# A change to a kernel

A Trainium2 kernel in Tile. Each change is traced through the code before it is run; then its result is given, and at the end why.

## The inputs

From the reference program:

~~~python
kernel_name = 'mk_cond_seq_d4_seqx_r4_36b2bd'
~~~

The reference program's inputs, by name, type and shape:

~~~text
x: float32 [64, 64, 256]
cond_256: float32 [64, 64]
L0_cond_norm_w: float32 [256, 64]
L0_cond_up_w: float32 [2048, 256]
L0_cond_down_w: float32 [256, 1024]
L1_cond_attn_gamma_w: float32 [256, 64]
L1_cond_attn_beta_w: float32 [256, 64]
L1_cond_W_q: float32 [256, 256]
L1_cond_W_k: float32 [256, 256]
L1_cond_W_v: float32 [256, 256]
L1_cond_W_o: float32 [256, 256]
L1_cond_attn_alpha_w: float32 [256, 64]
L1_cond_ffn_gamma_w: float32 [256, 64]
L1_cond_ffn_beta_w: float32 [256, 64]
L1_cond_gate_w: float32 [1024, 256]
L1_cond_hidden_w: float32 [1024, 256]
L1_cond_out_w: float32 [256, 1024]
L1_cond_out_b: float32 [256]
L1_cond_ffn_alpha_w: float32 [256, 64]
L2_cond_weight: float32 [256]
L2_cond_bias: float32 [256]
L2_cond_lin_w: float32 [256, 64]
L2_cond_lin_b: float32 [256]
L3_cond_Wd: float32 [128, 256]
L3_cond_bd: float32 [128]
L3_cond_Wu: float32 [256, 128]
L3_cond_bu: float32 [256]
L3_cond_Wdd: float32 [32768, 64]
L3_cond_bdd: float32 [32768]
L3_cond_Wdu: float32 [32768, 64]
L3_cond_bdu: float32 [32768]
~~~

## The kernel

This version passes the check below. Parts that the changes do not touch are left out, as marked.

~~~python
from contextlib import ExitStack
import concourse.bass as bass
import concourse.tile as tile
from concourse import mybir
from concourse.masks import make_identity
from concourse._compat import with_exitstack
F32 = mybir.dt.float32
F32R = mybir.dt.float32r
BF16 = mybir.dt.bfloat16
AF = mybir.ActivationFunctionType
ALU = mybir.AluOpType
AX = mybir.AxisListType
PSUM = bass.MemoryType.PSUM
DRAM = bass.MemoryType.DRAM
P = 128
NB = 64
L = 64
D = 256
NTOK = NB * L
T = 512
NBLK = NTOK // T
BB = T // L
TT = T // P
FF = 1024
BN = 128
X1 = 5
MAGIC = 12582912.0
V_NORM, V_AG, V_AB, V_AA, V_FG, V_FB, V_FA, V_LIN = range(8)
@with_exitstack
def tile_kernel(ctx: ExitStack, tc, xT, x, condT, cw, upT, downT, qkvT, woT, ghT, outT_w,
                vecs, rows, g1, g2, gb, out):
    nc = tc.nc
    const = ctx.enter_context(tc.tile_pool(name="const", bufs=1))
    wts = ctx.enter_context(tc.tile_pool(name="wts", bufs=1))
    main = ctx.enter_context(tc.tile_pool(name="main", bufs=1))
    dram = ctx.enter_context(tc.tile_pool(name="dram", bufs=1, space=DRAM))
    x1d = dram.tile([NTOK, D], F32, name="x1d")
    x2d = dram.tile([NTOK, D], F32, name="x2d")
    alphad = dram.tile([3, NB, D], F32, name="alphad")
    s1d = dram.tile([2, NB, 128, BN], F32, name="s1d")
    s2d = dram.tile([2, NB, 64, D], F32, name="s2d")
    pools = {}
    side = ExitStack()
    pools["kv"] = side.enter_context(tc.tile_pool(name="kv", bufs=1, side="right"))
    phase = ExitStack()
    pools["a"] = phase.enter_context(tc.tile_pool(name="a", bufs=1))
    pools["ps"] = phase.enter_context(tc.tile_pool(name="psa", bufs=1, space=PSUM))
    pools["tags"] = dict(mm=8)
    uid = [0]
    def bank(tag):
        uid[0] += 1
        tags = pools["tags"]
        if tag not in tags:
            tag = "mm"
        return pools["ps"].tile([P, 512], F32, tag=tag, bufs=tags[tag], name=f"{tag}_{uid[0]}")
    def banks(tag, n):
        uid[0] += 1
        return pools["ps"].tile([P, n, 512], F32, tag=tag, bufs=pools["tags"][tag], name=f"{tag}_{uid[0]}")
    def block(name):
        return main.tile([P, TT, D], F32, tag="x1", bufs=X1, name=name)
    def tok(ap, i):
        return ap[i * T:(i + 1) * T, :].rearrange("(t p) d -> p t d", p=P)
    def mm3(out, l, r, first, last):
        nc.tensor.matmul(out, lhsT=l[0], rhs=r[0], start=first, stop=False)
        nc.tensor.matmul(out, lhsT=l[0], rhs=r[1], start=False, stop=False)
        nc.tensor.matmul(out, lhsT=l[1], rhs=r[0], start=False, stop=last)
    def b3(ap):
        return ap.rearrange("p (b l) -> p b l", l=L)
    E = mybir.EngineType
# ... lines 70 to 72 left out
    ident = const.tile([P, P], F32, name="ident")
    make_identity(nc, ident)
    nhalf = const.tile([P, TT], F32, name="nhalf")
    nc.gpsimd.memset(nhalf, -0.5)
    ct = const.tile([P, NB], F32, name="ct")
    cwn = main.tile([64, D], F32, tag="st", bufs=2, name="cwn")
    nc.sync.dma_start(out=ct[0:64], in_=condT)
    nc.scalar.dma_start(out=cwn, in_=cw[:, V_NORM, :])
    gl = pools["a"].tile([P, NB], F32, name="gl")
    cv = const.tile([P, 8, 2, NB], F32, name="cv")
    vc = const.tile([P, 7, 2], F32, name="vc")
    w2 = const.tile([P, 2], F32, name="w2")
    par = const.tile([P, 2], F32, name="par")
    def bc(v, c, i, bs=slice(0, BB)):
        n = bs.stop - bs.start
        return cv[:, v, c, i * BB + bs.start:i * BB + bs.stop].unsqueeze(2).broadcast_to([P, n, L])
    def cond_vector(cwv, pb, o=0):
        for c in range(2):
            nc.tensor.matmul(pb[:, o + c * NB:o + (c + 1) * NB], lhsT=cwv[:, c * P:(c + 1) * P], rhs=ct[0:64],
                             start=True, stop=True)
        return pb[:, o:o + 2 * NB].rearrange("p (c b) -> p c b", c=2)
    def cond_norm():
        nc.vector.tensor_scalar(cv[:, V_NORM], cond_vector(cwn, bank("mm")), 1.0, None, ALU.add)
    crest = {}
    def cond_load():
        nc.sync.dma_start(out=vc, in_=vecs)
        bo = crest["bo"] = pools["a"].tile([NB, D], F32, name="bo")
        nc.sync.dma_start(out=bo, in_=rows[0:1, :].broadcast_to([NB, D]))
        cwt = crest["w"] = pools["kv"].tile([P, TT, 2, 8, 32], F32, tag="vb", bufs=2, name="cwt")[:, :2].rearrange("p a e h d -> p (a e) (h d)")
        nc.gpsimd.tensor_copy(cwt[:, 0, 0:1], gl[:, 0:1])
        nc.sync.dma_start(out=cwt[0:64], in_=cw[:, 1:5, :])
        nc.sync.dma_start(out=cwt[64:128, 0:3], in_=cw[:, 5:8, :])
    def cond_rest():
        part = const.tile([P, 1], mybir.dt.int32, name="part")
        nc.gpsimd.iota(part, pattern=[[0, 1]], base=0, channel_multiplier=1)
        pbit = const.tile([P, 1], mybir.dt.int32, name="pbit")
        nc.vector.tensor_scalar(pbit, part, 16, None, ALU.bitwise_and)
        pf = const.tile([P, 1], F32, name="pf")
        nc.vector.tensor_copy(pf, pbit)
        nc.vector.tensor_scalar(par[:, 1:2], pf, 1.0 / 16.0, None, ALU.mult)
        nc.vector.tensor_scalar(par[:, 0:1], pf, -1.0 / 16.0, 1.0, ALU.mult, ALU.add)
        nc.vector.tensor_tensor(w2, vc[:, 1, :], vc[:, 1, :], ALU.mult)
        bo = crest["bo"]
        al = main.tile([NB, 3, D], F32, tag="xn", bufs=1, name="al")
        pbs = [bank("mm") for _ in range(4)]
        cwt = crest["w"]
        for k in range(4):
            for c in range(2):
                for h in range(2 if k < 3 else 1):
                    hs = slice(64 * h, 64 * h + 64)
                    nc.tensor.matmul(pbs[h][:, (2 * k + c) * NB:(2 * k + c + 1) * NB],
                                     lhsT=cwt[hs, k, c * P:(c + 1) * P], rhs=ct[hs], start=True, stop=True)
        for h, k in ((0, V_AA - 1), (1, V_FA - 5)):
            hs = slice(64 * h, 64 * h + 64)
            nc.tensor.matmul(pbs[2 + h][:NB, :D], lhsT=ct[hs], rhs=cwt[hs, k], start=True, stop=True)
        src = [pb.rearrange("p (v c b) -> p v c b", c=2, b=NB) for pb in pbs[:2]]
        nc.vector.tensor_copy(cv[:, 1:5], src[0])
        nc.vector.tensor_copy(cv[:, 5:7], src[1][:, 0:2])
        for h in range(2):
            nc.vector.tensor_copy(al[:, h], pbs[2 + h][:NB, :D])
        th = main.tile([P, 2, NB], F32, tag="st", bufs=2, name="th")
        for c in range(2):
            nc.scalar.activation(th[:, c], src[1][:, 2, c], AF.Tanh, bias=vc[:, 3, c:c + 1])
        nc.vector.tensor_tensor(al[:, 2], al[:, 1], bo, ALU.mult)
        nc.gpsimd.dma_start(out=alphad.rearrange("v b d -> b v d"), in_=al)
        for c in range(2):
            nc.vector.tensor_scalar(th[:, c], th[:, c], vc[:, 2, c:c + 1], vc[:, 1, c:c + 1], ALU.add, ALU.mult)
            nc.vector.tensor_scalar(cv[:, V_LIN, c], th[:, c], vc[:, 2, c:c + 1], None, ALU.add)
    class Splitter:
        def __init__(self, eng, *jobs):
            self.eng = eng
            self.todo = [(hi, lo, src.rearrange("(c p) n -> p c n", p=P), c, slice(j, j + step))
                         for hi, lo, src, kc, n, step in jobs for c in range(kc) for j in range(0, n, step)]
            self.there = []
        def load(self):
            if self.todo:
                hi, lo, v, c, js = self.todo.pop(0)
                uid[0] += 1
                st = main.tile([P, 512], F32, tag="st", bufs=2, name=f"st{uid[0]}")[:, :js.stop - js.start]
                nc.sync.dma_start(out=st, in_=v[:, c, js])
                self.there.append((hi[:, c, js], lo[:, c, js], st))
        def turn(self):
            if self.there:
                hi, lo, st = self.there.pop(0)
                nc.scalar.copy(hi, st)
                self.eng.tensor_tensor(lo, st, hi.bitcast(F32), ALU.subtract)
            self.load()
    def two(pool, name, kc, n):
        return [pool.tile([P, kc, n], F32R, name=f"{name}{k}") for k in range(2)]
    qkv = two(wts, "qkv", 2, 3 * D)
    wo = two(wts, "wo", 2, D)
    def rsqrt(ss, scale, eps, name, n=TT):
        ms = main.tile([P, TT], F32, tag="ms", bufs=2, name=f"ms_{name}")
        nc.gpsimd.tensor_scalar(ms[:, :n], ss, scale, eps, ALU.mult, ALU.add)
        rs = main.tile([P, TT], F32, tag="rs", bufs=2, name=f"rs_{name}")
        nc.gpsimd.tensor_tensor(rs[:, :n], ms[:, :n], nhalf[:, :n], ALU.pow)
        return rs
    def rms(xb, name):
        ss = main.tile([P, TT], F32, tag="ss", bufs=2, name=f"ss{name}")
        for t in range(TT):
            junk = main.tile([P, D], F32, tag="junk", bufs=1, name=f"junk{name}_{t}")
            nc.scalar.activation(junk, xb[:, t], AF.Square, accum_out=ss[:, t:t + 1])
        return rsqrt(ss, 1.0 / D, 1e-6, name)
    def parts(name):
        return [main.tile([P, 2, T], F32R, tag=k, bufs=2, name=f"{k}{name}") for k in ("xh", "xl")]
    def split(hl, c, xs, eng=None):
        nc.scalar.copy(hl[0][:, c], xs)
        (eng or nc.vector).tensor_tensor(hl[1][:, c], xs, hl[0][:, c].bitcast(F32), ALU.subtract)
    def norm_tm(xb, rs, name, scalar=False):
        xn = main.tile([P, TT, D], F32, tag="xn", bufs=1, name=f"xn{name}")
        for t in range(TT):
            if scalar:
                nc.scalar.activation(xn[:, t], xb[:, t], AF.Copy, scale=rs[:, t:t + 1])
            else:
                nc.vector.tensor_scalar(xn[:, t], xb[:, t], rs[:, t:t + 1], None, ALU.mult)
        return xn, parts(name)
    def norm_turn(xn, hl, i, c, vg, vb):
        pt = bank("mm")
        for t in range(TT):
            nc.tensor.transpose(pt[:, t * P:(t + 1) * P], xn[:, t, c * P:(c + 1) * P], ident)
        uid[0] += 1
        xg = main.tile([P, T], F32, tag="xg", bufs=2, name=f"xg{uid[0]}")
        nc.vector.tensor_tensor(b3(xg), b3(pt), bc(vg, c, i), ALU.mult)
        nc.gpsimd.tensor_tensor(b3(xg), b3(xg), bc(vb, c, i), ALU.add)
        return lambda: split(hl, c, xg, nc.gpsimd)
    def norm_fm(*args):
        norm_turn(*args)()
    def load_rows(which, tag, i):
        at = pools["bc"].tile([P, TT, D], F32, tag=tag, bufs=1, name=f"rows{which}_{i}")
        for h in range(2):
            src = alphad[which, i * BB:(i + 1) * BB, :].rearrange("(t h) d -> h t d", h=2)[h:h + 1]
            nc.sync.dma_start(out=at[h * 64:(h + 1) * 64], in_=src.broadcast_to([64, TT, D]))
        return at
    GC = 512
    gen_left = [(g, sd, k) for g, sd in ((g1, s1d), (g2, s2d)) for k in range(16384 // (2 * GC))]
    gen_loaded, gen_made, gen_staged, gen_halves, gen_count = [], [], [], [], [0]
    def gen_load(after=None):
        if gen_left:
            g, sd, k = gen_left.pop(0)
            ks = slice(k * 2 * GC, (k + 1) * 2 * GC)
            uid[0] += 1
            gt = pools["a"].tile([P, 2 * GC], F32, tag="gt", bufs=4, name=f"gt{uid[0]}")
            if after is not None:
                nc.gpsimd.tensor_copy(gt[:, 0:1], after)
            nc.sync.dma_start(out=gt, in_=g[:, ks])
            gen_loaded.append((gt, sd.rearrange("s b x y -> b s (x y)")[:, :, ks]))
    def gen_make():
        if gen_loaded:
            gt, dst = gen_loaded.pop(0)
            pb = [bank("gen") for _ in range(2)]
            for s, c in ((0, 0), (1, 1), (0, 1), (1, 0)):
                h = slice(s * 64, (s + 1) * 64)
                nc.tensor.matmul(pb[s][c * 64:(c + 1) * 64], lhsT=gl[h], rhs=gt[h, c * GC:(c + 1) * GC],
                                 start=True, stop=True, tile_position=(64 * s, 64 * c))
            gen_made.append((pb, dst))
    def gen_stage():
        if gen_made:
            pb, dst = gen_made.pop(0)
            uid[0] += 1
            k = gen_count[0]
            gen_count[0] += 1
            if k == 0:
                gen_halves.append(pools["kv"].tile([P, 2, 2, GC], F32, tag="kb", bufs=2, name="stgs"))
            stg = pools["kv"].tile([P, 2, GC], F32, tag="qf", bufs=2, name=f"stg{k}") if k % 2 else gen_halves[0][:, k // 2 % 2]
            for s in range(2):
                nc.scalar.copy(stg[:, s], pb[s])
            gen_staged.append((stg, dst))
    def gen_store():
        if gen_staged:
            stg, dst = gen_staged.pop(0)
            for c in range(2):
                nc.gpsimd.dma_start(out=dst[:, :, c * GC:(c + 1) * GC], in_=stg[c * 64:(c + 1) * 64])
    def l0(hooks):
        pool = pools["a"]
        up = two(pool, "up", 2, 2 * FF)
        wq = pool.tile([P, 8, D], BF16, name="wq")
        sa = const.tile([P, 2], F32, name="sa")
        sb = const.tile([P, 4], F32, name="sb")
        wm = sb[:, 1:2]
        blk, til = {}, {}
        ups, xfs = {}, {}
        def load_up(j, queue, chunks=slice(0, 2)):
            if j not in ups:
                ups[j] = main.tile([P, 2, 512], F32, tag="x1", bufs=X1, name=f"upst{j}")
            queue.dma_start(out=ups[j][:, chunks],
                            in_=upT.rearrange("(c p) n -> p c n", p=P)[:, chunks, j * 512:(j + 1) * 512])
        def half_hi(j, c):
            nc.scalar.copy(up[0][:, c, j * 512:(j + 1) * 512], ups[j][:, c])
        def half_lo(j, c):
            js = slice(j * 512, (j + 1) * 512)
            nc.vector.tensor_tensor(up[1][:, c, js], ups[j][:, c], up[0][:, c, js].bitcast(F32), ALU.subtract)
        def ternary_load():
            wd = pools["kv"].tile([P, 8, D], F32, tag="kb", bufs=2, name="wd")
            til["wd"] = [wd[:, 4 * j:4 * j + 4] for j in range(2)]
            for j in range(2):
                nc.gpsimd.tensor_copy(wd[:, 4 * j, 0:1], ups[3][:, j, 0:1])
            for j in range(2):
                nc.sync.dma_start(out=til["wd"][j], in_=downT.rearrange("(f p) d -> p f d", p=P)[:, 4 * j:4 * j + 4, :])
        def ternary():
            for j in range(2):
                wj = main.tile([P, 4, D], F32, tag="xn", bufs=1, name=f"wj{j}")
                nc.scalar.activation(wj, til["wd"][j], AF.Abs, accum_out=sa[:, j:j + 1])
        def ternary_rest():
            wd, ones = til.pop("wd"), til.pop("ones")
            pb = bank("mm")
            nc.tensor.matmul(pb[:, 0:2], lhsT=ones, rhs=sa, start=True, stop=True)
            nc.vector.tensor_reduce(sb[:, 0:1], pb[:, 0:2], AX.X, ALU.add)
            nc.vector.tensor_scalar(sb[:, 1:2], sb[:, 0:1], 1.0 / (FF * D), 1e-5, ALU.mult, ALU.max)
            nc.vector.reciprocal(sb[:, 2:3], sb[:, 1:2])
            for j in range(2):
                wj = main.tile([P, 4, D], F32, tag="xn", bufs=1, name=f"wk{j}")
                nc.vector.tensor_scalar(wj, wd[j], sb[:, 2:3], MAGIC, ALU.mult, ALU.add)
                nc.vector.tensor_scalar(wj, wj, -MAGIC, 1.0, ALU.add, ALU.min)
                nc.vector.tensor_scalar(wq[:, 4 * j:4 * j + 4, :], wj, -1.0, None, ALU.max)
        def prep_load(i):
            xf = pool.tile([P, 2, T], F32, tag="xf", bufs=1, name=f"xf{i}")
            xt = None if i == 0 else block(f"xt{i}")
            xfs[i] = xf
            blk[i] = [xt, None, parts(f"l0_{i}"), None]
            src = xT.rearrange("(c p) t -> p c t", p=P)[:, :, i * T:(i + 1) * T]
            if i == 0:
                nc.sync.dma_start(out=xf[:, :, :T // 2], in_=src[:, :, :T // 2])
            else:
                nc.sync.dma_start(out=xf, in_=src)
                nc.sync.dma_start(out=xt, in_=tok(x, i))
        def rest_load():
            xf = xfs[0]
            ups[3] = main.tile([P, 2, 512], F32, tag="x1", bufs=X1, name="upst3")
            ups[1] = main.tile([P, 2, 512], F32, tag="x1", bufs=X1, name="upst1")
            xt = blk[0][0] = block("xt0")
            nc.gpsimd.tensor_copy(ups[3][0:64, 0, 0:1], cwn[:, 0:1])
            load_up(3, nc.sync)
            load_up(1, nc.sync)
            nc.sync.dma_start(out=xt, in_=tok(x, 0))
            nc.sync.dma_start(out=xf[:, :, T // 2:], in_=xT.rearrange("(c p) t -> p c t", p=P)[:, :, T // 2:T])
            nc.sync.dma_start(out=ct[64:128], in_=condT)
        def prep_parts(i, bs=slice(0, BB)):
            xf, hl = xfs[i], blk[i][2]
            ts = slice(bs.start * L, bs.stop * L)
            xss = []
            for c in range(2):
                xs = main.tile([P, T], F32, tag="xg", bufs=2, name=f"xs{i}_{c}_{bs.start}")[:, ts]
                nc.vector.tensor_tensor(b3(xs), b3(xf[:, c, ts]), bc(V_NORM, c, i, bs), ALU.mult)
                xss.append(xs)
            for c in range(2):
                yield
                nc.scalar.copy(hl[0][:, c, ts], xss[c])
                nc.vector.tensor_tensor(hl[1][:, c, ts], xss[c], hl[0][:, c, ts].bitcast(F32), ALU.subtract)
        def prep_scale(i):
            blk[i][1] = rms(blk[i][0], f"l0_{i}")
        def first(tiles):
            for n in tiles:
                til[n] = pool.tile([P, FF], F32, tag="h", bufs=2, name=f"h{n}")
                til[n, 0] = bank("up"), bank("up")
            for k, off in enumerate((FF, 0)):
                o = slice(off, off + 512)
                for c in range(2):
                    for x, w in ((0, 0), (0, 1), (1, 0)):
                        for n in tiles:
                            ts = slice(n % TT * P, (n % TT + 1) * P)
                            nc.tensor.matmul(til[n, 0][k], lhsT=blk[n // TT][2][x][:, c, ts], rhs=up[w][:, c, o],
                                             start=c + x + w == 0, stop=c + x == 2)
        def upper(n, ch, part=None):
            i, t = divmod(n, TT)
            xt, rs, (xh, xl), _ = blk[i]
            ts = slice(t * P, (t + 1) * P)
            if ch == 0 and part is None:
                til[n] = pool.tile([P, FF], F32, tag="h", bufs=2, name=f"h{n}")
            h = til[n]
            if part is None:
                til[n, ch] = pg, pv = bank("up"), bank("up")
                for dst, off in ((pg, FF), (pv, 0)):
                    o = slice(off + ch * 512, off + (ch + 1) * 512)
                    for c in range(2):
                        mm3(dst, (xh[:, c, ts], xl[:, c, ts]), (up[0][:, c, o], up[1][:, c, o]), c == 0, c == 1)
            pg, pv = til.pop((n, ch))
            g = pool.tile([P, 512], F32, tag="g", bufs=2, name=f"g{n}_{ch}")
            nc.scalar.activation(g, pg, AF.Gelu, scale=rs[:, t:t + 1])
            nc.vector.scalar_tensor_tensor(h[:, ch * 512:(ch + 1) * 512], pv, rs[:, t:t + 1], g,
                                           ALU.mult, ALU.mult)
        def quant(n):
            h = til[n]
            am = pool.tile([P, 4], F32, tag="am", bufs=6, name=f"am{n}")
            nc.vector.tensor_reduce(am[:, 0:1], h, AX.X, ALU.max, apply_absolute_value=True)
            nc.vector.tensor_scalar(am[:, 1:2], am[:, 0:1], 1e-5, 1.0 / 127.0, ALU.max, ALU.mult)
            nc.vector.reciprocal(am[:, 2:3], am[:, 1:2])
            nc.vector.tensor_scalar(h, h, am[:, 2:3], MAGIC, ALU.mult, ALU.add)
            q = pool.tile([P, FF], BF16, tag="q", bufs=3, name=f"q{n}")
            nc.vector.tensor_scalar(q, h, -MAGIC, 127.0, ALU.add, ALU.min)
            qt = pool.tile([P, 8, P], BF16, tag="qt", bufs=5, name=f"qt{n}")
            nc.sync.dma_start_transpose(out=qt, in_=q)
            til[n] = (am, qt)
        def lower(n):
            i, t = divmod(n, TT)
            am, qt = til.pop(n)
            if t == 0 and i > 0:
                blk[i][3] = block(f"x1_{i}")
            xt, x1 = blk[i][0], blk[i][3]
            nc.vector.tensor_scalar(am[:, 3:4], am[:, 1:2], wm, None, ALU.mult)
            py = bank("mm")
            for f in range(8):
                nc.tensor.matmul(py[:, :D], lhsT=qt[:, f, :], rhs=wq[:, f, :], start=f == 0, stop=f == 7)
            nc.vector.scalar_tensor_tensor(x1[:, t], py[:, :D], am[:, 3:4], xt[:, t], ALU.mult, ALU.add)
            if t == TT - 1:
                nc.gpsimd.dma_start(out=tok(x1d, i), in_=x1)
                del blk[i]
        def warm(n):
            pb = bank("mm")
            for _ in range(n):
                nc.tensor.transpose(pb[:, :P], ident, ident)
        for c in range(2):
            load_up(2, nc.scalar, slice(c, c + 1))
        prep_load(0)
        til["ones"] = pool.tile([P, P], F32, name="ones")
        nc.scalar.activation(sa, nhalf[:, 0:2], AF.Gelu)
        nc.gpsimd.memset(til["ones"], 1.0)
        for c in range(2):
            load_up(0, nc.scalar, slice(c, c + 1))
        rest_load()
        warm(12)
        half_hi(2, 0)
        cond_norm()
        warm(10)
        for c, _ in enumerate(prep_parts(0, slice(0, BB // 2))):
            if c == 1:
                half_hi(2, 1)
            half_lo(2, c)
        for c in range(2):
            half_hi(0, c)
            half_lo(0, c)
        first((0, 1))
        for j in (3, 1):
            for c in range(2):
                half_hi(j, c)
                half_lo(j, c)
        prep_scale(0)
        for _ in prep_parts(0, slice(BB // 2, BB)):
            pass
        upper(0, 0, "rest")
        upper(1, 0, "rest")
        nc.vector.tensor_scalar(gl, ct, 0.1, None, ALU.mult)
        ordered.close()
        ordered.enter_context(tc.manual_schedule(engines=engines))
        N = NBLK * TT
        visits = (5, 8, 11, 15, 18, 22, 25, 29)
        for n in range(N + 2):
            if n < N:
                if n > 1:
                    upper(n, 0)
                if n == 0:
                    ternary_load()
                if n in visits:
                    for _ in range(4):
                        gen_make()
                        gen_stage()
                for _ in range(0 if n == 4 else 2 if n in visits and (n + 3 in visits or n == visits[-1]) else 1):
                    gen_load(blk[0][0][:, n, 0:1] if n < 4 else None)
                    gen_store()
                upper(n, 1)
                if n == 1:
                    ternary()
                    blk[0][3] = block("x1_0")
                if n == 2:
                    ternary_rest()
                if n % TT == 0 and n // TT + 1 < NBLK:
                    prep_load(n // TT + 1)
                if n % TT == 1 and n // TT + 1 < NBLK:
                    for _ in prep_parts(n // TT + 1):
                        pass
                if n % TT == 2 and n // TT + 1 < NBLK:
                    prep_scale(n // TT + 1)
            if n == N - 1:
                quant(n)
            for hook in hooks.get(n, ()):
                hook()
            if n < N - 1:
                quant(n)
            if n > 3:
                for k in range({4: 0, N + 1: N - 1}.get(n, n - 3), {N: N - 1, N + 1: N}.get(n, n - 2)):
                    lower(k)
    ablk, units = {}, {}
    def a_start(i):
        a_load(i)
        a_begin(i)
        a_scale(i)
    def a_load(i):
        x1 = block(f"ax1_{i}")
        nc.sync.dma_start(out=x1, in_=tok(x1d, i))
        ablk[i] = dict(x1=x1)
    def a_begin(i):
        ablk[i]["rs"] = rms(ablk[i]["x1"], f"a{i}")
    def a_scale(i):
        ablk[i]["n"] = norm_tm(ablk[i]["x1"], ablk[i]["rs"], f"a{i}")
    def a_norm(i, c):
        norm_fm(*ablk[i]["n"], i, c, V_AG, V_AB)
    def a_val(i, tp):
        kv, vx = pools["kv"], pools["vx"]
        xh, xl = ablk[i]["n"][1]
        pv = bank("mm")
        for u in range(2):
            ts = slice((2 * tp + u) * P, (2 * tp + u + 1) * P)
            for c in range(2):
                mm3(pv[:, u * D:(u + 1) * D], (xh[:, c, ts], xl[:, c, ts]),
                    (qkv[0][:, c, 2 * D:], qkv[1][:, c, 2 * D:]), c == 0, c == 1)
        for e in range(2):
            nc.scalar.copy(vx[:, 2 * tp:2 * tp + 2, e, :, e * 16:(e + 1) * 16],
                           pv.rearrange("p (u e h d) -> p u e h d", u=2, e=2, d=16)[:, :, e])
        if tp == 0:
            return
        vb = kv.tile([P, TT, 2, 8, 32], F32, tag="vb", bufs=2, name=f"vb{i}")
        for e in range(2):
            for h in range(2):
                nc.sync.dma_start(out=vb[e * 64:(e + 1) * 64, :, h], in_=vx[h * 64:(h + 1) * 64, :, e])
        ablk[i]["vb"] = vb
        ablk[i]["qf"] = kv.tile([P, 2, T], F32, tag="qf", bufs=2, name=f"qf{i}")
        ablk[i]["kb"] = kv.tile([P, 2, BB, 2, L], F32, tag="kb", bufs=2, name=f"kb{i}")
    def a_qk(i, m, which):
        xh, xl = ablk[i]["n"][1]
        dst = bank("mm")
        o = slice(which * D + m * P, which * D + (m + 1) * P)
        for c in range(2):
            mm3(dst, (qkv[0][:, c, o], qkv[1][:, c, o]), (xh[:, c], xl[:, c]), c == 0, c == 1)
        if which == 0:
            nc.scalar.copy(ablk[i]["qf"][:, m], dst)
        else:
            for e in range(2):
                nc.scalar.activation(ablk[i]["kb"][:, m, :, e, :], b3(dst), AF.Copy, scale=par[:, e:e + 1])
    def a_ahead(i, k):
        [lambda: a_norm(i, 0), lambda: a_norm(i, 1), lambda: a_val(i, 0), lambda: a_val(i, 1),
         lambda: a_qk(i, 0, 1), lambda: a_qk(i, 0, 0), lambda: a_qk(i, 1, 1), lambda: a_qk(i, 1, 0)][k]()
    def a_score(w):
# ... lines 504 to 507 left out
        for u in range(2):
            for m in range(2):
                for j in range(4):
                    js = slice(32 * j, 32 * (j + 1))
                    for h in range(2):
                        b = 4 * tp + 2 * u + h
# ... lines 514 to 517 left out
        units[w] = dict(pS=pS, ex=[], pts=[], mx=pool.tile([P, 2, 32], F32, tag="mx", bufs=2, name=f"mx{w}"))
    def a_shift(w, e):
        pool, U = pools["b"], units[w]
        sv = U["pS"][:, 2 * e:2 * e + 2].rearrange("p j (a l) -> p (j a) l", l=L)
        ms = U["mx"][:, 0, 16 * e:16 * e + 16]
        nc.vector.tensor_reduce(ms, sv, AX.X, ALU.max)
        ex = pool.tile([P, 16, L], F32, tag="ex2", bufs=2, name=f"ex{w}_{e}")
        nc.vector.tensor_tensor(ex, sv, ms.unsqueeze(2).broadcast_to([P, 16, L]), ALU.subtract)
        U["ex"].append(ex)
    def a_exp(w, e):
        ex = units[w]["ex"][e]
        nc.scalar.activation(ex, ex, AF.Exp, scale=0.25)
    def a_sum(w, e):
        pool, U = pools["b"], units[w]
        nc.vector.tensor_reduce(U["mx"][:, 1, 16 * e:16 * e + 16], U["ex"][e], AX.X, ALU.add)
    def a_recip(w):
        pool, U = pools["b"], units[w]
        rz = U["rz"] = pool.tile([P, 4, 4, 2], F32, tag="rz", bufs=2, name=f"rz{w}")
        nc.vector.reciprocal(rz, U["mx"][:, 1].rearrange("p (j a h) -> p a j h", j=4, h=2))
    def a_rows(w):
        rp = units[w]["rp"] = pools["b"].tile([P, 32, 16], F32, tag="rp", bufs=1, name=f"rp{w}")
        nc.scalar.copy(rp, units[w]["rz"].rearrange("p a j h -> p (a j h)").unsqueeze(2).broadcast_to([P, 32, 16]))
    def a_turn(w, e):
        U = units[w]
        pv = U["ex"][e].rearrange("p (b h) l -> p b (h l)", h=2)
        pt = pools["b"].tile([P, 2, 512], F32, tag="pts", bufs=2, name=f"pts{w}_{e}")
        for k in range(2):
# ... lines 545 to 547 left out
            if w % 2 == 1 and k == 1:
                nc.vector.tensor_copy(pt[:, k], pT)
            else:
                nc.scalar.copy(pt[:, k], pT)
        U["pts"].append(pt)
    def a_weigh(w):
        i, tp = w // 2, w % 2
        pool = pools["b"]
        U = units.pop(w)
# ... lines 557 to 566 left out
        of = pool.tile([P, 512], F32, tag="of", bufs=1, name=f"of{w}")
        nc.scalar.copy(of, po)
        pr = bank("mm")
        for a in range(4):
            nc.tensor.transpose(pr[:, a * P:(a + 1) * P], rp[:, 8 * a:8 * a + 8].rearrange("p h d -> p (h d)"), ident)
        nc.vector.tensor_tensor(of, of, pr, ALU.mult)
        units[w, "f"] = of
    def a_parts(w):
        pool = pools["b"]
        of = units.pop((w, "f"))
        oh = pool.tile([P, 512], F32R, tag="oh", bufs=3, name=f"oh{w}")
        ol = pool.tile([P, 512], F32R, tag="ol", bufs=3, name=f"ol{w}")
        nc.scalar.copy(oh, of)
        (nc.vector if w == 2 * NBLK - 1 else nc.gpsimd).tensor_tensor(ol, of, oh.bitcast(F32), ALU.subtract)
        units[w, "o"] = (oh, ol)
    def a_project(w):
# ... lines 583 to 586 left out
        x1, at, x2 = ablk[i]["x1"], ablk[i]["at"], ablk[i]["x2"]
        py = bank("mm")
# ... lines 589 to 592 left out
        dst = x2[:, 2 * tp:2 * tp + 2]
        nc.vector.tensor_tensor(dst, py.rearrange("p (t d) -> p t d", d=D), at[:, 2 * tp:2 * tp + 2], ALU.mult)
        nc.gpsimd.tensor_tensor(dst, dst, x1[:, 2 * tp:2 * tp + 2], ALU.add)
        if tp == 1:
            nc.gpsimd.dma_start(out=tok(x2d, i), in_=x2)
            del ablk[i]
    fblk, fun = {}, {}
    KEPT = (8 * NBLK - 4, 8 * NBLK - 3)
    def f_start(i):
        f_load(i)
        f_begin(i)
        f_scale(i)
    def f_load(i):
        x2 = block(f"fx2_{i}")
        nc.sync.dma_start(out=x2, in_=tok(x2d, i))
        fblk[i] = dict(x2=x2)
    def f_begin(i):
        fblk[i]["rs"] = rms(fblk[i]["x2"], f"f{i}")
    def f_scale(i):
        fblk[i]["n"] = norm_tm(fblk[i]["x2"], fblk[i]["rs"], f"f{i}", i > 0)
    def f_norm(i, c):
        norm_fm(*fblk[i]["n"], i, c, V_FG, V_FB)
    def f_rows(i):
        fblk[i]["at"] = load_rows(1, "alpha", i)
        fblk[i]["ab"] = load_rows(2, "ab", i)
    def f_base(i):
        x2, ab = fblk[i]["x2"], fblk[i]["ab"]
        for tp in range(TT // 2):
            s = slice(2 * tp, 2 * tp + 2)
            nc.gpsimd.tensor_tensor(x2[:, s], x2[:, s], ab[:, s], ALU.add)
    def f_products(n):
        i, f = divmod(n, 8)
        gh = pools["gh"]
        xh, xl = fblk[i]["n"][1]
        pg, pv = bank("gh"), bank("gh")
        for dst, off in ((pg, 0), (pv, FF)):
            o = slice(off + f * P, off + (f + 1) * P)
            for c in range(2):
                mm3(dst, (gh[0][:, c, o], gh[1][:, c, o]), (xh[:, c], xl[:, c]), c == 0, c == 1)
        return pg, pv
    def f_inner(n):
        pg, pv = f_products(n)
        sg = main.tile([P, T], F32, tag="st", bufs=2, name=f"sg{n}")
        nc.scalar.activation(sg, pg, AF.Silu)
        nc.vector.tensor_tensor(sg, pv, sg, ALU.mult)
        return sg
    def f_keep(n):
        pg, pv = f_products(n)
        nc.scalar.copy(room[n][:, 0], pg)
        nc.vector.tensor_copy(room[n][:, 1], pv)
    def f_silu(n):
        nc.scalar.activation(room[n][:, 0], room[n][:, 0], AF.Silu)
    def f_kept(n):
        g, v = room[n][:, 0], room[n][:, 1]
        nc.vector.tensor_tensor(g, v, g, ALU.mult)
        return g
    def f_parts(n, sg):
        pool = pools["b"]
        if n in KEPT:
            if n == KEPT[0]:
                fun["kept"] = parts("kept")
            h_hi, h_lo = (k[:, n - KEPT[0]] for k in fun["kept"])
        else:
            h_hi = pool.tile([P, T], F32R, tag="oh", bufs=3, name=f"hhi{n}")
            h_lo = pool.tile([P, T], F32R, tag="ol", bufs=3, name=f"hlo{n}")
        nc.scalar.copy(h_hi, sg)
        nc.vector.tensor_tensor(h_lo, sg, h_hi.bitcast(F32), ALU.subtract)
        fun[n] = (h_hi, h_lo)
    def f_outer(n, tiles=range(TT)):
        i, f = divmod(n, 8)
        h_hi, h_lo = fun[n]
        wout = pools["wout"]
        if f == 0:
            fblk[i]["acc"] = [bank("acc") for _ in range(2)]
        acc = fblk[i]["acc"]
        for t in tiles:
            ts = slice(t * P, (t + 1) * P)
            mm3(acc[t // 2][:, (t % 2) * D:(t % 2 + 1) * D], (h_hi[:, ts], h_lo[:, ts]),
                (wout[0][:, f], wout[1][:, f]), f == 0 and t % 2 == 0, f == 7 and t % 2 == 1)
    def f_scaled(i, k):
        B = fblk[i]
        if k == 0:
            B["x3"] = block(f"x3_{i}")
            B["st"] = pools["c"].tile([P, TT, 6], F32, tag="bst", bufs=2, name=f"bst{i}")
            B["mv"] = pools["c"].tile([P, TT, 2], F32, tag="bmv", bufs=2, name=f"bmv{i}")
        s = slice(2 * k, 2 * k + 2)
        nc.vector.tensor_tensor(B["x3"][:, s], B["acc"][k].rearrange("p (t d) -> p t d", d=D), B["at"][:, s], ALU.mult)
    def f_added(i, k):
        B = fblk[i]
        s = slice(2 * k, 2 * k + 2)
        nc.vector.tensor_tensor(B["x3"][:, s], B["x3"][:, s], B["x2"][:, s], ALU.add)
    def f_stats(i, k):
        B = fblk[i]
        for t in (2 * k, 2 * k + 1):
            nc.vector.bn_stats(B["st"][:, t], B["x3"][:, t])
            nc.vector.bn_aggr(B["mv"][:, t], B["st"][:, t])
    def f_center(i, tiles, rs):
        B, n, t0 = fblk[i], len(tiles), tiles[0]
        nm = pools["c"].tile([P, TT], F32, tag="nm", bufs=2, name=f"nm{i}_{t0}")
        nc.vector.scalar_tensor_tensor(nm[:, :n], B["mv"][:, t0:t0 + n, 0], -1.0, rs[:, :n], ALU.mult, ALU.mult)
        for k, t in enumerate(tiles):
            nc.scalar.activation(B["x3"][:, t], B["x3"][:, t], AF.Identity, bias=nm[:, k:k + 1], scale=rs[:, k:k + 1])
    def f_weights(i, which):
        pool = pools["c"]
        B = fblk[i]
        B[which] = []
        for k in range(2):
            bs = slice(i * BB + 4 * k, i * BB + 4 * k + 4)
            if which == "wd":
                w = pool.tile([P, 4, 2, BN], F32, tag="wd", bufs=4, name=f"wd{i}_{k}")
                for c in range(2):
                    nc.sync.dma_start(out=w[:, :, c, :], in_=s1d[c, bs].rearrange("b d n -> d b n"))
            else:
                w = pool.tile([P, 4, D], F32, tag="wu", bufs=4, name=f"wu{i}_{k}")
                for s in range(2):
                    nc.sync.dma_start(out=w[s * 64:(s + 1) * 64], in_=s2d[s, bs].rearrange("b n d -> n b d"))
            B[which].append(w)
    def f_common(i, which, k):
        w = fblk[i][which][k]
        if which == "wd":
            w = w.rearrange("p b c n -> p b (c n)")
        row = pools["bias"][:, int(which == "wu")]
        for h in range(2):
            nc.gpsimd.tensor_tensor(w[:, 2 * h:2 * h + 2], w[:, 2 * h:2 * h + 2],
                                    row.unsqueeze(1).broadcast_to([P, 2, D]), ALU.add)
    def f_adapt(i, c):
        B = fblk[i]
        if c == 0:
            B["x4"] = pools["c"].tile([P, 2, T], F32, tag="x4", bufs=2, name=f"x4_{i}")
        pt = bank("mm")
        for t in range(TT):
            nc.tensor.transpose(pt[:, t * P:(t + 1) * P], B["x3"][:, t, c * P:(c + 1) * P], ident)
        nc.vector.scalar_tensor_tensor(b3(B["x4"][:, c]), b3(pt), w2[:, c:c + 1], bc(V_LIN, c, i),
                                       ALU.mult, ALU.add)
    def f_turn(i, k):
        B = fblk[i]
        if k == 0:
            B["x4"] = pools["c"].tile([P, 2, T], F32, tag="x4", bufs=2, name=f"x4_{i}")
# ... lines 731 to 735 left out
        H = T // 2
        for c in range(2):
            nc.vector.scalar_tensor_tensor(
                b3(B["x4"][:, c, k * H:(k + 1) * H]), b3(pt[:, c * H:(c + 1) * H]), w2[:, c:c + 1],
                cv[:, V_LIN, c, i * BB + 4 * k:i * BB + 4 * k + 4].unsqueeze(2).broadcast_to([P, 4, L]),
                ALU.mult, ALU.add)
    def f_down(i, half=None):
        B = fblk[i]
        if half in (None, 0):
            B["dn"] = pools["c"].tile([P, T], F32, tag="dn", bufs=1, name=f"dn{i}")
        b0, b1 = (0, BB) if half is None else (half * BB // 2, (half + 1) * BB // 2)
        pd = bank("mm" if half is None else "acc")
        for b in range(b0, b1):
            for c in range(2):
                for s in range(2):
                    nc.tensor.matmul(pd[s * 64:(s + 1) * 64, (b - b0) * L:(b - b0 + 1) * L],
                                     lhsT=B["wd"][b // 4][:, b % 4, c, s * 64:(s + 1) * 64],
                                     rhs=B["x4"][:, c, b * L:(b + 1) * L], start=c == 0, stop=c == 1,
                                     tile_position=(0, 64 * s))
        nc.scalar.activation(B["dn"][:, b0 * L:b1 * L], pd[:, :(b1 - b0) * L], AF.Relu, bias=vc[:, 5, 0:1])
    def f_up_products(i, half=None, between=lambda pus: None):
        B = fblk[i]
        b0, b1 = (0, BB) if half is None else (half * BB // 2, (half + 1) * BB // 2)
        pus = []
        for c in range(2):
            pu = bank("mm" if half is None else "gh")
            pus.append(pu)
            for b in range(b0, b1):
# ... lines 764 to 772 left out
    def f_up_store(i, pus, half=None, chunks=range(2)):
        B = fblk[i]
        if half in (None, 0) and chunks[0] == 0:
            B["yo"] = pools["c"].tile([P, 2, T], F32, tag="yo", bufs=1, name=f"yo{i}") if i + 1 < NBLK else \
                main.tile([P, 2, T], F32, tag="xn", bufs=1, name=f"yo{i}")
        yo, n = B["yo"], T if half is None else T // 2
        o = 0 if half is None else half * n
        for c in chunks:
            nc.vector.scalar_tensor_tensor(yo[:, c, o:o + n], pus[c][:, :n], vc[:, 4, c:c + 1], B["x4"][:, c, o:o + n],
                                           ALU.add, ALU.add)
            nc.sync.dma_start(out=out[c * P:(c + 1) * P, i * T + o:i * T + o + n], in_=yo[:, c, o:o + n])
    def f_last(i):
        B = fblk[i]
        def outer(k, steps):
            for f in steps:
                f_outer(8 * i + f, range(2 * k, 2 * k + 2))
        def root(k):
            return rsqrt(B["mv"][:, 2 * k:2 * k + 2, 1], 1.0, 1e-5, f"ln{i}_{k}", 2)
# ... lines 791 to 813 left out
    vx = pools["vx"] = pools["kv"].tile([P, TT, 2, 8, 32], F32, name="vx")
    nc.gpsimd.memset(vx, 0.0)
    splits = Splitter(nc.vector, (qkv[0], qkv[1], qkvT, 2, 3 * D, 256), (wo[0], wo[1], woT, 2, D, 256))
    hooks = {2: [cond_load], 6: [cond_rest], 7: [splits.load]}
# ... lines 818 to 821 left out
    def turn_ahead(c):
        turned.append(norm_turn(*ablk[1]["n"], 1, c, V_AG, V_AB))
# ... lines 824 to 834 left out
    fw = ctx.enter_context(tc.tile_pool(name="fw", bufs=1, reuse_waits="tile"))
    pools["b"] = pools["bc"] = ctx.enter_context(tc.tile_pool(name="b", bufs=1, reuse_waits="tile"))
    phase = ExitStack()
    pools["ps"] = phase.enter_context(tc.tile_pool(name="psb", bufs=1, space=PSUM, reuse_waits="tile"))
    pools["tags"] = dict(S=1, mm=4)
    pools["gh"] = two(fw, "gh", 2, 2 * FF)
    pools["wout"] = two(fw, "wout", 8, D)
    splits = Splitter(nc.gpsimd, (*pools["gh"], ghT, 2, 2 * FF, 512), (*pools["wout"], outT_w, 8, D, 256))
    splits.load()
    N = NBLK * 8
    W = 2 * NBLK
    def rooms():
        kv = pools["kv"]
        k0 = kv.tile([P, 2, 2, T], F32, tag="kb", bufs=2, name="keep0")
        k1 = kv.tile([P, 2, T], F32, tag="qf", bufs=2, name="keep1")
        return [k0[:, 0], k0[:, 1], k1]
    def a_norm_turn(i, c):
        if i < NBLK:
            return norm_turn(*ablk[i]["n"], i, c, V_AG, V_AB)
        return norm_turn(*fblk[0]["n"], 0, c, V_FG, V_FB)
    late = []
    for w in range(W):
        i, tp = divmod(w, 2)
        todo = [lambda k=k: a_ahead(i + 1, k) for k in ((2, 3, 4) if tp == 0 else (5, 6, 7))]
        if i + 1 == NBLK:
            if tp == 0:
                room = rooms()
            todo = [lambda: f_keep(0), lambda: f_keep(1)] if tp == 0 else [lambda: f_keep(2), lambda: a_turn(w, 0)]
            todo.append((lambda: None) if tp == 0 else (lambda: f_silu(0)))
        a_score(w)
        a_shift(w, 0)
# ... lines 866 to 910 left out
    pools["ps"] = ctx.enter_context(tc.tile_pool(name="psc", bufs=1, space=PSUM, reuse_waits="tile"))
# ... lines 912 to 936 left out
    pools["c"] = ctx.enter_context(tc.tile_pool(name="c", bufs=1, side="right", reuse_waits="tile"))
    bias = pools["bias"] = pools["c"].tile([P, 2, D], F32, name="bias")
    gbt = pools["c"].tile([P, 4, D], F32, tag="yo", bufs=1, name="gbt")
    nc.sync.dma_start(out=gbt, in_=gb)
    late = []
    for n in range(5, N):
# ... lines 943 to 954 left out
        if more and f in (5, 6):
            late = [norm_turn(*fblk[i + 1]["n"], i + 1, f - 5, V_FG, V_FB)]
        up = i - 2 if more and f == 7 else i - 2 if not more and f == 0 else -1
        if up >= 0:
            def between(pus):
                f_up_store(up, pus, chunks=range(1))
                if more:
                    f_down(i - 1)
# ... lines 963 to 967 left out
        if n > 5:
            f_outer(n - 2, range(2 if n - 2 in KEPT else TT))
        if n == 6:
            for k in range(2):
                nc.vector.scalar_tensor_tensor(bias[:, k], gbt[:, 2 * k + 1], 0.1, gbt[:, 2 * k], ALU.mult, ALU.add)
        if i > 0:
            if f == 1:
# ... lines 975 to 987 left out
        if f == 2 and i > 0:
            f_rows(i)
        if f == (6 if more else 1):
            f_weights(i, "wd")
        if f == (7 if more else 1):
            f_weights(i, "wu")
        if more and f == 7:
            f_common(i, "wd", 0)
            f_base(i)
        if i > 0 and f == 0:
            f_common(i - 1, "wd", 1)
        if i > 0 and f in (3, 4):
            f_common(i - 1, "wu", f - 3)
# ... lines 1001 to 1008 left out
def kernel(x, cond_256, L0_cond_norm_w, L0_cond_up_w, L0_cond_down_w, L1_cond_attn_gamma_w,
# ... lines 1010 to 1017 left out
    def col(v):
        v = np.asarray(v)
        if v.shape[0] == P:
            return np.stack([v, v], axis=1)
        return v.reshape(2, P).T
# ... lines 1023 to 1030 left out
    def gmat(w, n0, n1):
        wt = np.asarray(w).reshape(n0, n1, 64).transpose(2, 1, 0).reshape(64, 2, n0 * n1 // 2)
        return wt.transpose(1, 0, 2).reshape(P, n0 * n1 // 2)
# ... lines 1034 to 1047 left out
    args = {k: nc.dram_tensor(f"in_{k}", v.shape, mybir.dt.from_np(v.dtype), kind="ExternalInput").ap()
            for k, v in arrays.items()}
    args["out"] = nc.dram_tensor("out_y", (D, NTOK), F32, kind="ExternalOutput").ap()
# ... lines 1051 to 1056 left out
~~~

## The check

Each version is built for the chip and then run in the instruction-level simulator with its race detector on. The run must end, and the outputs must be finite and agree with the reference within bounds. A version can fail by a data race, a semaphore race, a deadlock, NaN or inf, wrong values, a read of memory that it has not written, or a refusal by the build. The simulator fills memory that was never written with NaN and refuses most reads of bytes that still belong to an earlier tile. Tile gives a tile its slot at its first write; tiles of one tag take their slots in the order in which the code first writes them, while other ready work may be reordered; a deadlock over slots is found when the kernel is built.

## Change 1, to the kernel above

~~~diff
--- before.py
+++ after.py
@@ -265,7 +265,7 @@
             wd = pools["kv"].tile([P, 8, D], F32, tag="kb", bufs=2, name="wd")
             til["wd"] = [wd[:, 4 * j:4 * j + 4] for j in range(2)]
             for j in range(2):
-                nc.gpsimd.tensor_copy(wd[:, 4 * j, 0:1], ups[3][:, j, 0:1])
+                nc.gpsimd.tensor_copy(wd[:, 4 * j, 0:1], ups[1][:, j, 0:1])
             for j in range(2):
                 nc.sync.dma_start(out=til["wd"][j], in_=downT.rearrange("(f p) d -> p f d", p=P)[:, 4 * j:4 * j + 4, :])
         def ternary():
@@ -291,7 +291,8 @@
             blk[i] = [xt, None, parts(f"l0_{i}"), None]
             src = xT.rearrange("(c p) t -> p c t", p=P)[:, :, i * T:(i + 1) * T]
             if i == 0:
-                nc.sync.dma_start(out=xf[:, :, :T // 2], in_=src[:, :, :T // 2])
+                for c in range(2):
+                    nc.sync.dma_start(out=xf[:, c, :T // 2], in_=src[:, c, :T // 2])
             else:
                 nc.sync.dma_start(out=xf, in_=src)
                 nc.sync.dma_start(out=xt, in_=tok(x, i))
@@ -300,10 +301,10 @@
             ups[3] = main.tile([P, 2, 512], F32, tag="x1", bufs=X1, name="upst3")
             ups[1] = main.tile([P, 2, 512], F32, tag="x1", bufs=X1, name="upst1")
             xt = blk[0][0] = block("xt0")
-            nc.gpsimd.tensor_copy(ups[3][0:64, 0, 0:1], cwn[:, 0:1])
+            nc.gpsimd.tensor_copy(ups[3][:, 0, 0:1], xf[:, 0, 0:1])
             load_up(3, nc.sync)
+            nc.sync.dma_start(out=xt, in_=tok(x, 0))
             load_up(1, nc.sync)
-            nc.sync.dma_start(out=xt, in_=tok(x, 0))
             nc.sync.dma_start(out=xf[:, :, T // 2:], in_=xT.rearrange("(c p) t -> p c t", p=P)[:, :, T // 2:T])
             nc.sync.dma_start(out=ct[64:128], in_=condT)
         def prep_parts(i, bs=slice(0, BB)):
@@ -380,12 +381,12 @@
             pb = bank("mm")
             for _ in range(n):
                 nc.tensor.transpose(pb[:, :P], ident, ident)
-        for c in range(2):
-            load_up(2, nc.scalar, slice(c, c + 1))
+        load_up(2, nc.scalar, slice(0, 1))
         prep_load(0)
         til["ones"] = pool.tile([P, P], F32, name="ones")
         nc.scalar.activation(sa, nhalf[:, 0:2], AF.Gelu)
         nc.gpsimd.memset(til["ones"], 1.0)
+        load_up(2, nc.scalar, slice(1, 2))
         for c in range(2):
             load_up(0, nc.scalar, slice(c, c + 1))
         rest_load()
@@ -393,19 +394,25 @@
         half_hi(2, 0)
         cond_norm()
         warm(10)
-        for c, _ in enumerate(prep_parts(0, slice(0, BB // 2))):
-            if c == 1:
+        for c in range(2):
+            xs = main.tile([P, T], F32, tag="xg", bufs=2, name=f"xs0_{c}_0")[:, :T // 2]
+            (xh, xl), ts = blk[0][2], slice(0, T // 2)
+            nc.vector.tensor_tensor(b3(xs), b3(xfs[0][:, c, ts]), bc(V_NORM, c, 0, slice(0, BB // 2)), ALU.mult)
+            nc.scalar.copy(xh[:, c, ts], xs)
+            half_lo(2, c)
+            nc.vector.tensor_tensor(xl[:, c, ts], xs, xh[:, c, ts].bitcast(F32), ALU.subtract)
+            if c == 0:
                 half_hi(2, 1)
-            half_lo(2, c)
         for c in range(2):
             half_hi(0, c)
             half_lo(0, c)
         first((0, 1))
         for j in (3, 1):
+            if j == 1:
+                prep_scale(0)
             for c in range(2):
                 half_hi(j, c)
                 half_lo(j, c)
-        prep_scale(0)
         for _ in prep_parts(0, slice(BB // 2, BB)):
             pass
         upper(0, 0, "rest")
@@ -426,7 +433,7 @@
                         gen_make()
                         gen_stage()
                 for _ in range(0 if n == 4 else 2 if n in visits and (n + 3 in visits or n == visits[-1]) else 1):
-                    gen_load(blk[0][0][:, n, 0:1] if n < 4 else None)
+                    gen_load(ups[1][:, n % 2, n:n + 1] if n < 4 else None)
                     gen_store()
                 upper(n, 1)
                 if n == 1:
~~~

### Trace

1. The diff in order.
 - `ternary_load`: the two gpsimd seeds of `wd` read `ups[1][:, j, 0:1]` instead of `ups[3]`.
 - `prep_load(0)`: one DMA of the first half of `xf` becomes two, one per `c`.
 - `rest_load`: the seed of `ups[3]` reads `xf[:, 0, 0:1]` on 128 partitions instead of `cwn` on 64. The `xt` DMA moves ahead of `load_up(1)` (tag "x1", `bufs=5`).
 - Start of `l0`: chunk 1 of `ups[2]` is loaded after `prep_load(0)`, the Gelu and the memset.
 - The first half of `prep_parts(0)` is written inline (tag "xg", tiles `blk[0][2]`, `up`).
 - `prep_scale(0)` moves between the halves of j=3 and j=1.
 - `gen_load` at n<4 takes its seed from `ups[1][:, n % 2, n:n + 1]` instead of `xt0`.

2. Does `ups[1]` hold data when the new readers come? `rest_load` sets `ups[1]`, then `load_up(1, nc.sync)` finds j in `ups` and writes `ups[1][:, 0:2]`, all 2x512 columns on 128 partitions. `ternary_load` at n=0 reads column 0 of chunks 0 and 1. `gen_load` reads (chunk, column) = (0,0), (1,1), (0,2), (1,3) for n=0..3. All lie in the written range, and both operands are `[P, 1]` F32 in SBUF, legal for gpsimd. The call at n=4 is skipped by `0 if n == 4`, and later calls pass `None`. The reads are traced after the write, so Tile orders them by the recorded dependency.

3. Does `ups[1]` now live too long for tag "x1"? First writes in code order are: `upst2`, `upst0`, `upst3` (the seed), `xt0`, `upst1`. These fill five slots. The sixth is `xt1` in `prep_load(1)` at n=0, the seventh `xt2` in `prep_load(2)` at n=4, the eighth `x1_0` in `lower(0)` at n=4. `block("x1_0")` at n=1 takes no slot before that write.
 `upst2`, `upst0` and `upst3` have their last readers in `half_lo`, before the main loop, so three slots come free for those three tiles. The ninth is `x1_1` in `lower(4)` at n=7; the tenth is `xt3` at n=8.

4. Which slots can the ninth and tenth get? `upst1` is last read by the gpsimd copy at n=3. `xt0` is last read by `lower(3)`, at n=6, since n=4 runs lower 0 and 1, n=5 runs 2, and n=6 runs 3. So both slots are free in program order before n=7. Neither release waits on an instruction issued after the tile that needs it. Even if slots went strictly in turn, `x1_1` would take `xt0`'s at n=7 and `xt3` would take `upst1`'s at n=8. No cycle arises here.

5. Does the change of `gen_load` remove an order that something needs? The copy writes `gt[:, 0:1]`, and `nc.sync.dma_start(out=gt, in_=g[:, ks])` then overwrites all of `gt`. The seed value never reaches a matmul; it only delays the DMA. The DMA is still after the copy by the write-after-write on `gt`. The same holds for `wd`, whose `wd[:, 4 * j, 0:1]` is overwritten by the two `downT` DMAs, and for `ups[3]`.

6. Is the new seed of `ups[3]` reading written bytes? `xf[:, 0, 0:1]` is in chunk 0, columns 0..255, written by the c=0 DMA of `prep_load(0)`, called before `rest_load`. The two DMAs have destinations `[P, 256]` and sources `src[:, c, :256]`, also `[P, 256]`, and together they cover `[P, 2, 256]` as the single one did. The later DMA of `xf[:, :, 256:]` touches other columns. The Trainium skill's DMA page says DMAs on one queue are not ordered in completion, so the order must come from a semaphore; the gpsimd copy has the recorded dependency on the c=0 DMA, and Tile generates that wait.

7. Could sync and gpsimd block each other? Sync order: the xf c=0 and c=1 DMAs, `load_up(3)`, `xt`, `load_up(1)`, the xf second half, `ct[64:128]`. `load_up(3)` waits for the gpsimd seed, and the seed waits for the xf c=0 DMA, ahead of it on sync. The chain runs forward only. `cwn` is still loaded on the scalar queue and read by `cond_norm`; dropping the gpsimd reader takes away only a delay.

8. Is chunk 1 of `ups[2]` loaded before it is read? `load_up(2, nc.scalar, slice(0, 1))` creates the tile, and the second call finds j in `ups` and writes chunk 1. `half_hi(2, 0)` reads chunk 0. `half_hi(2, 1)` comes after both loads. `sa` is touched only by the Gelu, as before.

9. The inline loop by hand.
 - c=0: `xs` is `[P, 256]`, `b3` gives `[P, 4, 64]`, and `bc(V_NORM, 0, 0, slice(0, 4))` gives `[P, 4, 64]`. The scalar copy fills `xh[:, 0, 0:256]`, `half_lo(2, 0)` reads the result of `half_hi(2, 0)`, and the subtraction fills `xl[:, 0, 0:256]`. Then `half_hi(2, 1)`.
 - c=1: the same with chunk 1, and `half_lo(2, 1)` follows `half_hi(2, 1)`.
 `blk[0][2]` is the two-element list from `parts`, so the unpacking works. The values are those of the old generator.

10. Can that order stall? Vector: mult0, lo(2,0), sub0, mult1, lo(2,1), sub1. Scalar: hi(2,0), copy0, hi(2,1), copy1. copy0 needs mult0; sub0 needs copy0; copy1 needs mult1, which stands behind sub0. All edges run forward. "xg" has two buffers for these two tiles; `xs0_0_4` comes after their last readers. Names differ by the `_0` and `_4` ends.

11. Do the new locals of `l0` (`xs`, `xh`, `xl`, `ts`) shadow a closure name? `prep_parts`, `upper` and `first` each bind their own. `x`, used by `tok(x, i)`, is not assigned in `l0` itself. Closed.

12. Is `prep_scale(0)` in its new place legal? It reads `blk[0][0]`, set in `rest_load`, whose DMA was traced earlier. Scalar runs hi(3), four Squares, hi(1); vector's lo(1) needs only hi(1). `rs` is set before `upper(0, 0, "rest")`. The "ss", "ms" and "rs" tags get one tile each there.

13. Do the matmuls read all their inputs? `first` uses `up` columns 1024..1535 (j=2) and 0..511 (j=0), both split beforehand, and tokens 0..255. `upper(0, 1)` at n=0 uses j=3 and j=1, both split before the loop. No PSUM bank or accumulation flag changes.

14. Weighing: no fault was found. The riskiest new access is the read of `ups[1]` up to n=3, which lengthens a slot's life in tag "x1". It is closed by `load_up(1, nc.sync)` before it and by the first writes at n=0 and n=4, which three earlier releases serve. The lines left out do not touch these buffers as far as the printed text shows. The forecast is a pass.

Verdict before the run: it passes the check (chance of passing: 92 in 100).

### Result

The version passed the check.

## Why change 1 passed

A near version deadlocked:

~~~text
DeadlockException: Deadlock detected!
Tile xf1_270 (needed by I-274, InstDMACopy from kernel.py::297) is waiting for a slot of tag 'xf' of pool 'a' (bufs=1); all of that tag's slots are held by xf0_111.
Tile mm_24_429 (needed by I-436, InstMatmult from kernel.py::64) is waiting for a slot of tag 'mm' of pool 'psa' (bufs=8); all of that tag's slots are held by mm_14_328, mm_15_329, mm_17_348, mm_18_349, mm_19_365, mm_20_408, mm_21_409, mm_23_428.
If the tiles on a line above must be live at the same time, raise bufs= for their tag or give some of them another tag.
  line 1058, in kernel: with tile.TileContext(nc) as tc:
~~~

From that version to this one:

~~~diff
--- before.py
+++ after.py
@@ -434,5 +434,5 @@
                         gen_stage()
                 for _ in range(0 if n == 4 else 2 if n in visits and (n + 3 in visits or n == visits[-1]) else 1):
-                    gen_load(xfs[0][:, n % 2, T // 2:T // 2 + 1] if n < 4 else None)
+                    gen_load(ups[1][:, n % 2, n:n + 1] if n < 4 else None)
                     gen_store()
                 upper(n, 1)
~~~

The likeliest break was the tile that seeds `gen_load` for n = 0 to 3, because a late reader keeps its slot. Here it is `ups[1][:, n % 2, n:n + 1]`, tag "x1", `bufs=X1` with X1 = 5. Before the n = 3 copy the loop first-writes only one new "x1" tile, `xt1` in `prep_load(1)` at n = 0. `upst2`, `upst0` and `upst3` had their last readers in `half_lo` before the loop, so it has a slot. `xt2` and `x1_0` come at n = 4.

The near version read `xfs[0]` instead. Tag "xf" has `bufs=1`. `prep_load(1)` writes `xf1` at n = 0, while the `gen_load` calls at n = 1, 2 and 3 still read `xf0`. The message says this: `xf1_270`, needed by I-274, waits while `xf0_111` holds the only slot.

The likely closure is on gpsimd. The n = 3 copy stands behind the `rsqrt` of `prep_scale(1)` at n = 2, which needs the Squares on scalar; these stand behind the scalar copies of `prep_parts(1)` at n = 1, which need the vector mult that reads `xf1`. The engines under `manual_schedule` are not printed. The "mm" line is likely a consequence.

The rule is from the code and message: a one-slot tile must have no reader that depends on its successor's write.

The trace in hindsight. The forecast was right. Steps 3 and 4 decided it: they list the "x1" first writes, with the sixth at n = 0, the seventh and eighth at n = 4, the ninth at n = 7 and the tenth at n = 8, and the recount agrees. Step 8 is false where it says "`sa` is touched only by the Gelu": `ternary` writes it through `accum_out=sa[:, j:j + 1]`, and `ternary_rest` reads it as `rhs=sa`. That does not affect the result. The pass settles the open doubts about slots for this build and about the reordered first half in the simulator. A run on the chip is not run.

To carry over. When a delaying copy is given another source tile, count that tag's slots and list the first writes of its later tiles up to the copy's last trip. With `bufs=1`, check whether any late read depends on the successor's write.
